# A change to a kernel

A Trainium2 kernel in raw Bass. Each change is traced through the code before it is run; then its result is given, and at the end why.

## The inputs

From the reference program:

~~~python
kernel_name = 'mk_adaln_d1_jaxref_r2_8c51b6'
~~~

The reference program's inputs, by name, type and shape:

~~~text
L0_attn_x: float32 [1, 8192, 512]
L0_attn_A: float32 [512, 16, 16]
L0_attn_Bm: float32 [512, 16]
L0_attn_Cm: float32 [512, 16]
L0_attn_Dm: float32 [512]
L0_attn_ln_w: float32 [512]
L0_attn_ln_b: float32 [512]
L0_attn_W_out: float32 [512, 512]
L0_attn_b_out: float32 [512]
L0_ffn_Win: float32 [512, 64]
L0_ffn_bin_: float32 [64]
L0_ffn_W1: float32 [64, 16]
L0_ffn_b1: float32 [64, 16]
L0_ffn_W2: float32 [64, 16]
L0_ffn_b2: float32 [64]
L0_ffn_Wout: float32 [64, 512]
L0_ffn_bout: float32 [512]
L0_c: float32 [1, 512]
L0_wmod: float32 [512, 3072]
~~~

## The kernel

This version passes the check below. Parts that the changes do not touch are left out, as marked.

~~~python
import numpy as np
import concourse.bass as bass
from concourse import mybir
from contextlib import ExitStack
P = 128
D = 512
T = 8192
NS = 16
L = P
NC = T // L
GC = P // NS
NG = D // GC
HALVES = 2
HG = NG // HALVES
HD = D // HALVES
OCT = HG // 8
LEVELS = 7
PW = L
LW = L // 2
H0 = L - NC
SCANS = 6
STEPS = LEVELS * OCT
SSTEPS = SCANS * OCT
HSTEPS = STEPS + SSTEPS
QB = D // P
M = 64
INNER = 16
EPS = 1e-5
TPS = 4
NT = NC // TPS
TPU = 2
NU = NC // TPU
UW = TPU * P
XS = 11
XF = 7
FP = 2
LAG = 6
BR = 32
RELU_RING = 4
XR = 14
XC = 6
CB = 8
NB = NC // CB
MOD_STEP = 8
LNB = 4
LNA = 8
BDR = 4
BW = 4 * NS
QD = range(0, P, BW)
def adaln_ssm_kernel(nc, x_in, A_in, Bm_in, Cm_in, Dm_in, lnw_in, lnb_in, Wo_in, bo_in,
                     Win_in, bin_in, W1_in, b1_in, W2_in, b2_in, Wout_in, bout_in, c_in, wmod_in, out):
    f32 = mybir.dt.float32
    bf16 = mybir.dt.bfloat16
    ALU = mybir.AluOpType
    ACT = mybir.ActivationFunctionType
    AX = mybir.AxisListType
    kscr = nc.dram_tensor("kernel_taps", [D, 2 * L], f32, kind="Internal").ap()
    x_t = x_in[0].rearrange("(c p) d -> p c d", p=P)
    out_t = out[0].rearrange("(c p) d -> p c d", p=P)
    ctx = ExitStack()
    with ctx:
        def sb(name, shape, dt=f32):
            return ctx.enter_context(nc.sbuf_tensor(name, shape, dt))
        def sem(name):
            return ctx.enter_context(nc.semaphore(name))
        XY = sb("XY", [P, NB, D // 2, CB, 2])
        def column(c):
            return XY[:, c // CB, :, c % CB, :]
        def rows_of(ap):
            return ap.rearrange("p (i a) -> p i a", a=2)
        def pair_of(i):
            return XY[:, :, i, :, :].rearrange("p b c a -> p b (c a)")
        def channel(d):
            return XY[:, :, d // 2, :, d % 2]
        def flat_block(b):
            return XY[:, b, :, :, :].rearrange("p i c a -> p (i c a)")
        A0 = sb("arenaA", [P, 8736])
        PV = A0[:, 0:HG * 144].rearrange("p (g w) -> p g w", w=144)
        WP = A0[:, 4608:4608 + HG * 129].rearrange("p (g w) -> p g w", w=129)
# ... lines 80 to 82 left out
        UR = C0[:, 4096:5120]
        ROWS = sb("ROWS", [P, 4, D])
        ident = sb("ident", [P, P])
        bcs = sb("bcs", [P, 256])
        mask8 = sb("mask8", [P, GC])
        par = sb("par", [P, 2])
        par4 = sb("par4", [P, 4])
        ST = sb("ST", [P, 3, NC])
        ccol = sb("ccol", [P, QB])
        DmT = sb("DmT", [P, QB])
        cbsb = sb("cbsb", [P, 2 * QB])
        lnwb = sb("lnwb", [P, 2 * QB])
        bs6 = sb("bs6", [P, 4, 6])
        half_neg = sb("half_neg", [P, 8])
        CA1, SA, GA, GB = (ROWS[:, i, :] for i in range(4))
        mean_x, rstd_x, nmr_x = (ST[:, i, :] for i in range(3))
        wm = [flat_block(4 + i // 2)[:, (i % 2) * 2048:(i % 2 + 1) * 2048].rearrange("p (k n) -> p k n", k=QB) for i in range(6)]
        crep = GB.rearrange("p (k m) -> p k m", k=4)
        bcn = bcs[:, 0:128]
        CST = bcs[:, 0:128]
        BCT = bcs[:, 128:256]
        CM = UR.rearrange("p (g c) -> p g c", c=4 * GC)
        Uring = C0[:, 5120:6144].rearrange("p (r w) -> p r w", r=2)
        ktz = C0[:, 6144:6656].rearrange("p (b w) -> p b w", b=2)
        BDH = UR.rearrange("p (r h c) -> p r h c", r=2, h=GC)
        Tring = C0[:, 5120:8192].rearrange("p (r h i) -> p r h i", r=3, h=GC)
        xst = [C0[:, 5120 + r * D:5120 + (r + 1) * D] for r in range(XC)]
        xst += [flat_block(NB - 1)[:, r * D:(r + 1) * D] for r in range(XR - XC)]
        def slot(c):
            return c % XR if c < NC - 2 else c - (NC - 2)
        def turn(c):
            return 16 * (c // XR + 1) if c < NC - 2 else 16 * ((NC - 3) // XR + 2)
        ktu = C0[:, 6656:6912].rearrange("p (b w) -> p b w", b=2)
        ktsa = C0[:, 6912:7168].rearrange("p (b w) -> p b w", b=2)
        kts = C0[:, 7168:7424]
        zT = A0[:, 0:2048].rearrange("p (r q t) -> p r q t", r=2, q=QB)
        x2T = A0[:, 2048:4096].rearrange("p (r q t) -> p r q t", r=2, q=QB)
        hatX = A0[:, 4096:5120].rearrange("p (t d) -> p t d", t=TPU)
        rr = A0[:, 5120:6144].rearrange("p (r t) -> p r t", r=RELU_RING)
        gS = GA.rearrange("p (r t) -> p r t", r=2)
        hatY = C0[:, 0:1024].rearrange("p (t d) -> p t d", t=TPU)
        xr = [C0[:, 1024 * i:1024 * (i + 1)].rearrange("p (t d) -> p t d", t=TPU) for i in (1, 4, 5, 6, 7)]
        xr += [A0[:, 1024 * i:1024 * (i + 1)].rearrange("p (t d) -> p t d", t=TPU) for i in (6, 7)]
# ... lines 126 to 140 left out
        SB = b1f[:, 128:192]
# ... lines 142 to 145 left out
        ffc = sb("ffc", [P, 3 * INNER + 4])
        W1c, b1c, W2c = (ffc[:, i * INNER:(i + 1) * INNER] for i in range(3))
        b2c, binc = ffc[:, 48:49], ffc[:, 49:50]
        bx6 = sb("bx6", [P, TPU, 6])
        mvy = sb("mvy", [P, TPS, 2])
        mvx = sb("mvx", [P, 2, TPU, 2])
        sy = sb("sy", [P, 2, 2, TPS])
        s2 = sb("s2", [P, 2, 2, TPU])
        PS = ctx.enter_context(nc.psum_tensor("PS", [P, 8, 512], f32))
        def pv_ps(r):
            return PS[:, 2 * r:2 * r + 2, :].rearrange("p b (s w) -> p (b s) w", w=128)
        def w_ps(r):
            return PS[:, 4 + r, :].rearrange("p (g w) -> p g w", w=64)
        S = {}
        for name in ("consts", "ident_r", "ld_c", "ld_bc", "ld_A", "ld_small", "silu_r", "crep_r", "mod_mm", "mod_ev",
                     "bct_mm", "bct_ev", "par_r", "pad_r", "v0_r", "w0_r",
                     "bn_r", "rst_r", "xh_r", "dchain", "pchain", "em_r", "pick_r", "cst_mm", "cst_ev", "parca_r", "suf_r",
                     "ksa_r", "ktt_mm", "ktt_ev", "yb_mm", "yb_ev", "sv_r",
                     "bdp_r", "bdt_r", "lvl_mm", "lvl_ev", "scan_h", "cm_r", "kz_r", "k_mm", "w128_mm", "w128_ev", "kt_r", "k_saved",
                     "ut_mm", "ut_ev", "u_mm", "u_ev", "bdh_r", "o_mm", "t_mm", "y_ev", "bz_r",
                     "ld_wo", "wo_tr", "wo_ev", "ld_w", "prep_r", "prep_mm",
                     "ty_mm", "gelu_r", "o1_mm", "x2_r", "yst", "yr_r", "yh_r", "x2st", "x2rs", "xh2_r", "tx_mm", "xT_r",
                     "s_mm", "relu_r", "ffn_r", "o2_mm", "x3_r", "xres_r"):
            S[name] = sem(name)
        ld_wm = [sem(f"ld_wm{j}") for j in range(6)]
        x_ld = [sem(f"x_ld{r}") for r in range(XR)]
        t_ld = [sem(f"t_ld{r}") for r in range(3)]
        xc_ld = [sem(f"xc_ld{r}") for r in range(XS)]
        x_st = [sem(f"x_st{r}") for r in range(XS)]
        MOD_ORDER = [1, 0, 4, 3, 2, 5]
        H_A, H_B = range(INNER // 2), range(INNER // 2, INNER)
        def tiles_of(n):
            return range(NC * n // STEPS, NC * (n + 1) // STEPS)
        block = ctx.enter_context(nc.Block())
        @block.sync
        def _(sp):
            with nc.allow_non_contiguous_dma(reason="columns of a few hundred elements"):
                sp.dma_start(ccol[:, :], c_in[0].rearrange("(k p) -> p k", p=P)).then_inc(S["ld_c"], 16)
                sp.dma_start(bcn[0:64, :], Bm_in.rearrange("(g c) n -> g (c n)", c=GC)).then_inc(S["ld_bc"], 16)
                sp.dma_start(bcn[64:128, :], Cm_in.rearrange("(g c) n -> g (c n)", c=GC)).then_inc(S["ld_bc"], 16)
                wv = wmod_in.rearrange("(k p) n -> p k n", p=P)
            Av = A_in.rearrange("(g c) n m -> (c n) g m", c=GC)
            def load_A(half):
                sp.dma_start(PV[:, :, PW:PW + NS], Av[:, half * HG:(half + 1) * HG, :]).then_inc(S["ld_A"], 16)
            load_A(0)
            with nc.allow_non_contiguous_dma(reason="columns of a few hundred elements"):
# ... lines 192 to 194 left out
            def load_x(c):
                if c >= XR:
                    sp.wait_ge(S["xh_r"], (c - XR if c < NC - 2 else NC - 8 + slot(c)) + 1)
                sp.dma_start(xst[slot(c)], x_t[:, c, :]).then_inc(x_ld[slot(c)], 16)
            for c in range(NC):
# ... lines 200 to 204 left out
            def load_last_weights(g):
                with nc.allow_non_contiguous_dma(reason="columns of a few hundred elements"):
                    if g == 1:
                        sp.wait_ge(S["lvl_mm"], HALVES * HSTEPS)
                        sp.dma_start(WoN, Wo_in.rearrange("(o p) d -> p o d", p=P)).then_inc(S["ld_wo"], 16)
                    if g == 4:
                        sp.dma_start(WinS[:, :, :], Win_in.rearrange("(q p) m -> p q m", p=P)).then_inc(S["ld_w"], 16)
                    if g in (5, 6):
                        rows = slice(64 * (g - 5), 64 * (g - 4))
                        for dst, src in ((W1c, W1_in), (b1c, b1_in), (W2c, W2_in)):
                            sp.dma_start(dst[rows, :], src).then_inc(S["ld_w"], 16)
                    if g in (7, 8):
                        rows = slice(64 * (g - 7), 64 * (g - 6))
                        sp.dma_start(b2c[rows, :], b2_in.rearrange("(m a) -> m a", a=1)).then_inc(S["ld_w"], 16)
                        sp.dma_start(binc[rows, :], bin_in.rearrange("(m a) -> m a", a=1)).then_inc(S["ld_w"], 16)
                    if g == 11:
                        sp.wait_ge(S["wo_tr"], QB)
                        sp.dma_start(b1row, bo_in.partition_broadcast(P)).then_inc(S["ld_w"], 16)
                        sp.dma_start(b2row, bout_in.partition_broadcast(P)).then_inc(S["ld_w"], 16)
                    if g in (12, 13):
                        sp.dma_start(WoutN[64 * (g - 12):64 * (g - 11), :], Wout_in).then_inc(S["ld_w"], 16)
            for half in range(HALVES):
                if half:
                    sp.wait_ge(S["o_mm"], half * HG)
                    sp.wait_ge(S["bdh_r"], half * HG)
                    load_A(half)
                sp.wait_ge(S["kt_r"], 2 * (half + 1))
                sp.dma_start(kscr[half * HD:(half + 1) * HD, :].rearrange("(b p) w -> p b w", p=P), ktz).then_inc(S["k_saved"], 16)
                sp.wait_ge(S["k_saved"], 16 * (half + 1))
                sp.wait_ge(S["u_mm"], 8 * (half + 1))
                sp.wait_ge(S["yb_mm"], half + 1)
                for g in range(HG):
                    n = half * HG + g
                    if n >= 3:
                        sp.wait_ge(S["t_mm"], n - 2)
                    row = (half * HG + g) * GC
                    src = bass.AP(kscr.tensor, row * 2 * L, [[1, P], [2 * L, GC], [1, L]])
                    sp.dma_start(Tring[:, n % 3, :, :], src).then_inc(t_ld[n % 3], 16)
                    if half == HALVES - 1:
                        load_last_weights(g)
            sp.wait_ge(S["t_mm"], NG)
            sp.wait_ge(S["bdh_r"], NG)
            def load_unit(u):
                sp.dma_start(xr[u % XS], x_t[:, u * TPU:(u + 1) * TPU, :]).then_inc(xc_ld[u % XS], 16)
            for u in range(XS):
                if u == 0:
                    sp.wait_ge(S["prep_r"], 2)
                if u == XF:
                    sp.wait_ge(S["yh_r"], CB)
                load_unit(u)
            for u in range(NU):
                b = u % XS
                sp.wait_ge(S["x3_r"], TPU * (u + 1))
                sp.dma_start(out_t[:, u * TPU:(u + 1) * TPU, :], xr[b]).then_inc(x_st[b], 16)
                if u + XS < NU:
                    sp.wait_ge(x_st[b], 16 * (u // XS + 1))
# ... lines 261 to 264 left out
        def _(gp):
            nch = [0]
            def chain(ins):
                nch[0] += 1
                ins.then_inc(S["pchain"], 1)
                gp.wait_ge(S["pchain"], nch[0])
            chain(gp.memset(ident[:, :], 0.0))
            gp.affine_select(out=ident[:, :], in_=ident[:, :], compare_op=ALU.not_equal, fill=1.0, base=0,
                             pattern=[[-1, P]], channel_multiplier=1).then_inc(S["ident_r"], 1)
            gp.memset(PV[:, :, PW - LW:PW - 1], 0.0).then_inc(S["pad_r"], 1)
            gp.memset(half_neg[:, :], -0.5).then_inc(S["consts"], 1)
            gp.memset(ones_bf[:, :], 1.0).then_inc(S["consts"], 1)
# ... lines 277 to 279 left out
            gp.affine_select(out=mask8[:, :], in_=mask8[:, :], compare_op=ALU.is_ge, fill=0.0, base=NS - 1,
                             pattern=[[NS, GC]], channel_multiplier=-1).then_inc(S["consts"], 1)
            gp.wait_ge(S["consts"], 3)
            def rstd_of(var, mean, rstd, nmr, w, done):
                chain(gp.tensor_scalar(rstd, var, EPS, 0.0, ALU.add, ALU.add))
                chain(gp.tensor_tensor(rstd, rstd, half_neg[:, 0:w], ALU.pow))
                chain(gp.tensor_tensor(nmr, mean, rstd, ALU.mult))
                gp.tensor_scalar(nmr, nmr, -1.0, 0.0, ALU.mult, ALU.add).then_inc(done, 1)
            def power_blocks(half, n):
                step = half * HSTEPS + n
                if n < OCT:
                    gp.wait_ge(S["ld_A"], 16 * (half + 1))
                else:
                    gp.wait_ge(S["lvl_ev"], step - OCT + 1)
                if step >= BDR:
                    gp.wait_ge(S["lvl_mm"], step - BDR + 1)
                    gp.wait_ge(S["bdt_r"], step - BDR + 1)
                src = PV[:, 8 * (n % OCT):8 * (n % OCT) + 8, PW:PW + NS].unsqueeze(2).to_broadcast([P, 8, 4, NS])
                msk = par4[:, :].unsqueeze(1).unsqueeze(3).to_broadcast([P, 8, 4, NS])
                gp.tensor_tensor(BDs[:, step % BDR, :, :].rearrange("p g (a m) -> p g a m", m=NS), src, msk,
                                 ALU.mult).then_inc(S["bdp_r"], 1)
            gp.wait_ge(S["par_r"], 6)
            for half in range(HALVES):
                base = half * HSTEPS
                for n in range(STEPS):
                    power_blocks(half, n)
                    if half == 0:
                        for c in tiles_of(n):
                            c1 = 0 if c == 0 else c + 2
                            if c1 % LNB == 0 and c1 < NC:
                                gp.wait_ge(S["bn_r"], c1 + LNB)
                                cc = slice(c1, c1 + LNB)
                                rstd_of(rstd_x[:, cc], mean_x[:, cc], rstd_x[:, cc], nmr_x[:, cc], LNB, S["rst_r"])
                    if half == 0 and n == STEPS - 4:
                        gp.wait_ge(S["cst_mm"], 1)
                        chain(gp.memset(suffix, 1.0))
                        gp.affine_select(out=suffix, in_=suffix, compare_op=ALU.is_ge, fill=0.0, base=0,
                                         pattern=[[-1, P]], channel_multiplier=1).then_inc(S["suf_r"], 1)
                    if n == STEPS - 2:
                        if half == 0:
                            gp.wait_ge(S["bct_ev"], 1)
                        else:
                            gp.wait_ge(S["o_mm"], half * HG)
                        chain(gp.memset(CM, 0.0))
                        for m in range(4):
                            cb = BCT[:, 64 + half * HG + m:64 + (half + 1) * HG:4].unsqueeze(2).to_broadcast([P, HG // 4, GC])
                            gp.tensor_tensor(CM[:, m::4, GC * m:GC * m + GC], cb,
                                             mask8[:, :].unsqueeze(1).to_broadcast([P, HG // 4, GC]), ALU.mult).then_inc(S["cm_r"], 1)
                if half == 0:
                    gp.wait_ge(S["xh_r"], NC)
                else:
                    gp.wait_ge(S["t_mm"], half * HG)
                gp.memset(ktz, 0.0).then_inc(S["kz_r"], 1)
                for i in range(OCT):
                    power_blocks(half, STEPS + i)
                gp.wait_ge(S["k_mm"], half + 1)
                gp.memset(BDH[:, :, :, 0:1], 0.0).then_inc(S["bz_r"], 1)
                for i in range(OCT, SSTEPS):
                    power_blocks(half, STEPS + i)
                for g in range(HG):
                    n = half * HG + g
                    if g % 8 == 0:
                        gp.wait_ge(S["scan_h"], half * SSTEPS + SSTEPS - OCT + g // 8 + 1)
                    if g >= 2:
                        gp.wait_ge(S["o_mm"], n - 1)
                    gp.tensor_tensor(BDH[:, g % 2, :, 1:NC], PV[:, g, H0:H0 + NC - 1].unsqueeze(1).to_broadcast([P, GC, NC - 1]),
                                     mask8[:, :].unsqueeze(2).to_broadcast([P, GC, NC - 1]), ALU.mult).then_inc(S["bdh_r"], 1)
            def rstd_y(v):
                gp.wait_ge(S["yst"], v + 1)
                if v >= 2:
                    gp.wait_ge(S["yh_r"], TPS * (v - 1))
                rstd_of(mvy[:, :, 1], mvy[:, :, 0], sy[:, v % 2, 0, :], sy[:, v % 2, 1, :], TPS, S["yr_r"])
            def residual(u):
                gp.wait_ge(xc_ld[u % XS], 16 * (u // XS + 1))
                for t in range(TPU):
                    c = TPU * u + t
                    chain(gp.tensor_scalar(tmp, xr[u % XS][:, t, :], rstd_x[:, c:c + 1], nmr_x[:, c:c + 1], ALU.mult, ALU.add))
                    chain(gp.tensor_tensor(tmp, tmp, Grow, ALU.mult))
                    gp.tensor_tensor(xr[u % XS][:, t, :], xr[u % XS][:, t, :], tmp, ALU.add).then_inc(S["xres_r"], 1)
                    gp.wait_ge(S["xres_r"], c + 1)
            gp.wait_ge(S["prep_r"], 2)
            rstd_y(0)
            residual(0)
            rstd_y(1)
            residual(1)
# ... lines 365 to 374 left out
        @block.scalar
        def _(act):
            act.wait_ge(S["ld_c"], 16)
            act.activation(ccol[:, :], ccol[:, :], ACT.Silu).then_inc(S["silu_r"], 1)
            act.wait_ge(S["bct_mm"], 1)
            act.activation(BCT, PS[:, 7, 0:128], ACT.Copy).then_inc(S["bct_ev"], 1)
            act.wait_ge(S["bct_ev"], 1)
            def normalise_x(c):
                act.wait_ge(S["rst_r"], c // LNB + 1)
                if c % CB == 0 and 4 <= c // CB < 7:
                    act.wait_ge(S["mod_mm"], 2 * (c // CB - 3))
                if c == NC - CB:
                    act.wait_ge(S["xh_r"], NC - CB)
                act.activation(column(c), rows_of(xst[slot(c)]), ACT.Identity, scale=rstd_x[:, c:c + 1],
                               bias=nmr_x[:, c:c + 1]).then_inc(S["xh_r"], 1)
            for half in range(HALVES):
                base = half * HSTEPS
                if half:
                    act.wait_ge(S["o_mm"], half * HG)
                    act.wait_ge(S["bdh_r"], half * HG)
                act.activation(PV[:, :, PW - 1], BCT[:, half * HG:(half + 1) * HG], ACT.Copy).then_inc(S["v0_r"], 1)
                act.activation(WP[:, :, L], BCT[:, 64 + half * HG:64 + (half + 1) * HG], ACT.Copy).then_inc(S["v0_r"], 1)
                for c in tiles_of(0) if half == 0 else ():
                    normalise_x(c)
                for n in range(STEPS):
                    if half == 0 and n + 1 < STEPS:
                        for c in tiles_of(n + 1):
                            normalise_x(c)
                    k, o, r, w = n // OCT, n % OCT, (base + n) % 2, 2 ** (n // OCT)
                    if half == 0 and n == STEPS - 4:
                        act.wait_ge(S["cst_mm"], 1)
                        act.activation(CST, PS[:, 6, 0:128], ACT.Copy).then_inc(S["cst_ev"], 1)
                    act.wait_ge(S["lvl_mm"], base + n + 1)
                    act.activation(PV[:, 8 * o:8 * o + 8, PW:PW + NS], pv_ps(r)[:, :, LW:LW + NS], ACT.Copy)
                    act.activation(PV[:, 8 * o:8 * o + 8, PW - 2 * w:PW - w], pv_ps(r)[:, :, LW - w:LW], ACT.Copy)
                    act.activation(WP[:, 8 * o:8 * o + 8, L + 1 - 2 * w:L + 1 - w], w_ps(r)[:, :, LW - w:LW], ACT.Copy).then_inc(S["lvl_ev"], 1)
                act.wait_ge(S["w128_mm"], half + 1)
                act.activation(WP[:, :, 0], PS[:, 5, 0:HG], ACT.Copy).then_inc(S["w128_ev"], 1)
                for q in range(8):
                    n = 8 * half + q
                    act.wait_ge(S["ut_mm"], n + 1)
                    if q >= 2:
                        act.wait_ge(S["u_mm"], n - 1)
                    elif half:
                        act.wait_ge(S["t_mm"], half * HG)
                    act.activation(Uring[:, q % 2, :], PS[:, 6 + q % 2, :], ACT.Copy).then_inc(S["ut_ev"], 1)
                    if q == 5:
                        act.wait_ge(S["ktt_mm"], half + 1)
                        act.activation(kts, PS[:, 4, HD:2 * HD], ACT.Copy).then_inc(S["ktt_ev"], 1)
                act.wait_ge(S["yb_mm"], half + 1)
                act.wait_ge(S["sv_r"], half + 1)
                act.activation(PV[:, :, 0:GC], PS[:, 5, HD:2 * HD].rearrange("p (g h) -> p g h", h=GC), ACT.Copy).then_inc(S["yb_ev"], 1)
                for i in range(SSTEPS):
                    k, o, n = i // OCT, i % OCT, base + STEPS + i
                    r = n % 2
                    act.wait_ge(S["lvl_mm"], n + 1)
                    act.activation(PV[:, 8 * o:8 * o + 8, PW:PW + NS], pv_ps(r)[:, :, NC:NC + NS], ACT.Copy).then_inc(S["lvl_ev"], 1)
            def yhat(u):
                v = u * TPU // TPS
                act.wait_ge(S["yr_r"], v + 1)
                if u >= 1:
                    act.wait_ge(S["ty_mm"], 2 * u)
                for t in range(TPU):
                    i = (u * TPU + t) % TPS
                    act.activation(rows_of(hatY[:, t, :]), column(u * TPU + t), ACT.Identity, scale=sy[:, v % 2, 0, i:i + 1],
                                   bias=sy[:, v % 2, 1, i:i + 1]).then_inc(S["yh_r"], 1)
            def gelu(u, b):
                if u >= 2 and b == 0:
                    act.wait_ge(S["o1_mm"], TPU * (u - 1))
                act.wait_ge(S["ty_mm"], 2 * u + b + 1)
                for q in (2 * b, 2 * b + 1):
                    act.activation(zT[:, u % 2, q, :].rearrange("p (t i) -> p t i", i=P),
                                   PS[:, b, (q % 2) * UW:(q % 2 + 1) * UW].rearrange("p (t i) -> p t i", i=P)[:, :, ::-1],
                                   ACT.Gelu, scale=lnwb[:, q:q + 1], bias=lnwb[:, QB + q:QB + q + 1]).then_inc(S["gelu_r"], 1)
            def xhat2(u):
                act.wait_ge(S["x2rs"], u + 1)
                if u >= 1:
                    act.wait_ge(S["tx_mm"], 2 * u)
                for t in range(TPU):
                    act.activation(hatX[:, t, :], xr[u % XS][:, t, :], ACT.Identity, scale=s2[:, u % 2, 0, t:t + 1],
                                   bias=s2[:, u % 2, 1, t:t + 1]).then_inc(S["xh2_r"], 1)
            def x2_columns(u):
                if u >= 2:
                    act.wait_ge(S["s_mm"], u - 1)
                for b in range(2):
                    act.wait_ge(S["tx_mm"], 2 * u + b + 1)
                    act.activation(x2T[:, u % 2, 2 * b:2 * b + 2, :].rearrange("p q t -> p (q t)"), PS[:, b, :],
                                   ACT.Copy).then_inc(S["xT_r"], 1)
            def relus(p, hs):
                act.wait_ge(S["s_mm"], FP * (p + 1))
                for h in hs:
                    n = INNER * p + h
                    if n >= RELU_RING:
                        act.wait_ge(S["ffn_r"], n - RELU_RING + 1)
                    act.activation(rr[:, h % RELU_RING, :], PS[:, 5, 0:FP * P], ACT.Relu, scale=W1c[:, h:h + 1],
                                   bias=b1c[:, h:h + 1]).then_inc(S["relu_r"], 1)
# ... lines 471 to 492 left out
        def _(dve):
            nch = [0]
            def chain(ins):
                nch[0] += 1
                ins.then_inc(S["dchain"], 1)
                dve.wait_ge(S["dchain"], nch[0])
            dve.memset(WP[:, :, L + 1 - LW:L], 0.0).then_inc(S["pad_r"], 1)
            dve.wait_ge(S["silu_r"], 1)
            dve.tensor_copy(crep, ccol[:, :].unsqueeze(2).to_broadcast([P, QB, P])).then_inc(S["crep_r"], 1)
            dve.wait_ge(S["consts"], 3)
            for e in range(2):
                dve.reduce_sum(par[:, e:e + 1], mask8[:, e::2], AX.X).then_inc(S["par_r"], 1)
            for e in range(4):
                dve.reduce_sum(par4[:, e:e + 1], mask8[:, e::4], AX.X).then_inc(S["par_r"], 1)
            dve.wait_ge(S["par_r"], 6)
            dve.reduce_sum(em[:, 0:GC], ident[:, :].rearrange("p (j c) -> p c j", c=GC), AX.X).then_inc(S["em_r"], 1)
            dve.reduce_sum(em[:, GC:], ident[:, :].rearrange("p (j c) -> p j c", c=GC), AX.X).then_inc(S["em_r"], 1)
            dve.wait_ge(S["em_r"], 2)
            dve.tensor_copy(spread.rearrange("p (c n) -> p c n", n=NS), em[:, 0:GC].unsqueeze(2).to_broadcast([P, GC, NS])).then_inc(S["pick_r"], 1)
            def mod_rows(which):
                for i in which:
# ... lines 514 to 523 left out
                    elif j in (2, 5):
# ... lines 525 to 528 left out
                        ins = dve.scalar_tensor_tensor(out=row, in0=sgn, scalar=-1.0, in1=row, op0=ALU.add, op1=ALU.mult)
                        ins.then_inc(S["mod_ev"], 1)
                        dve.wait_ge(S["mod_ev"], i + 1)
                    else:
# ... lines 533 to 537 left out
                        if j == 4:
                            chain(ins)
                            ins = dve.tensor_scalar(dst, dst, 1.0, None, ALU.add)
                        ins.then_inc(S["mod_ev"], 1)
                        dve.wait_ge(S["mod_ev"], i + 1)
            def stats_x(c):
                dve.wait_ge(x_ld[slot(c)], turn(c))
                if c >= 4:
                    dve.wait_ge(S["bn_r"], c - 3)
                chain(dve.bn_stats(bs6[:, c % 4, :], xst[slot(c)]))
                dve.bn_aggr(ST[:, 0:2, c], bs6[:, c % 4, :]).then_inc(S["bn_r"], 1)
            def power_mats(half, n):
                step = half * HSTEPS + n
                if step >= BDR:
                    dve.wait_ge(S["lvl_mm"], step - BDR + 1)
                dve.wait_ge(S["bdp_r"], step + 1)
                dve.transpose(BDTs[:, step % BDR, :, :], BDs[:, step % BDR, :, :]).then_inc(S["bdt_r"], 1)
            def y_out(n, g):
                dve.wait_ge(S["t_mm"], n + 1)
                if g == 0:
                    dve.wait_ge(S["yb_ev"], n // HG + 1)
                i = n * GC // 2
                for a in range(2):
                    dst = XY[:, :, i:i + GC // 2, :, a].rearrange("p b i c -> p i b c")
                    src = PS[:, g % 4, :].rearrange("p (i a b c) -> p a i b c", a=2, b=NB, c=CB)[:, a, :, :, :]
                    row = PV[:, g, a:GC:2].unsqueeze(2).unsqueeze(3).to_broadcast([P, GC // 2, NB, CB])
                    ins = dve.tensor_tensor(dst, src, row, ALU.add)
                ins.then_inc(S["y_ev"], 1)
            def split_row(row, dst, k):
                up = PS[:, 7, :]
                if k < 2:
                    chain(dve.tensor_copy(part, row))
                    chain(dve.tensor_copy(up, part))
                    chain(dve.scalar_tensor_tensor(out=row, in0=up, scalar=em[:, k:k + 1], in1=row, op0=ALU.mult, op1=ALU.add))
                else:
                    chain(dve.tensor_scalar(dst, row, em[:, 2:3], None, ALU.mult))
# ... lines 574 to 604 left out
            for half in range(HALVES):
                base = half * HSTEPS
                for n in range(STEPS):
# ... lines 608 to 611 left out
                    if half == 0:
# ... lines 613 to 617 left out
                        if n == MOD_STEP + 12:
                            dve.tensor_tensor(picked.rearrange("p (s j) -> p s j", j=NS), casa[:, :].unsqueeze(2).to_broadcast([P, 2 * QB, NS]),
                                              em[:, GC:].unsqueeze(1).to_broadcast([P, 2 * QB, NS]), ALU.mult).then_inc(S["pick_r"], 1)
                for i in range(OCT):
                    power_mats(half, STEPS + i)
# ... lines 623 to 639 left out
                    dve.tensor_scalar(ktz[:, b, 0:L], ktu[:, b, :], casa[:, 2 * half + b:2 * half + b + 1], None, ALU.mult).then_inc(S["kt_r"], 1)
                for b in range(2):
                    dve.tensor_scalar(ktsa[:, b, :], ktu[:, b, :], casa[:, QB + 2 * half + b:QB + 2 * half + b + 1], None,
                                      ALU.mult).then_inc(S["ksa_r"], 1)
                dve.wait_ge(S["parca_r"], 2)
                dve.wait_ge(S["sv_r"], half + 1)
                for q in range(8):
                    n = 8 * half + q
                    dve.wait_ge(S["u_mm"], n + 1)
                    ps = PS[:, q % 4, :].rearrange("p (g c a) -> p g a c", g=4, a=2)
                    for i in range(4):
# ... lines 651 to 654 left out
                    for i in range(4):
                        g = half * HG + 4 * q + i
                        st = PV[:, 4 * q + i, H0:H0 + NC]
                        ins = dve.scalar_tensor_tensor(out=st, in0=ps[:, i, 1, :], scalar=parca[:, 1, g:g + 1], in1=st, op0=ALU.mult,
                                                       op1=ALU.add)
                    ins.then_inc(S["u_ev"], 1)
                dve.wait_ge(S["u_ev"], 8 * (half + 1))
                for i in range(SSTEPS):
# ... lines 663 to 668 left out
                for g in range(HG):
                    if half == HALVES - 1 and 7 <= g < 7 + QB:
                        q = g - 7
                        dve.wait_ge(S["wo_tr"], q + 1)
                        dve.tensor_tensor(WoT[:, q, :], PS[:, 6 + q % 2, :], GA, ALU.mult).then_inc(S["wo_ev"], 1)
                    y_out(half * HG + g, g)
                    if half == HALVES - 1:
                        last_weights(g)
            def y_stats(v, ts):
# ... lines 678 to 682 left out
                if ts[-1] == TPS - 1:
# ... lines 684 to 686 left out
                    for t in range(TPS):
                        ins = dve.bn_aggr(mvy[:, t, :], bs6[:, t, :])
                    ins.then_inc(S["yst"], 1)
            def first_residual(u, t):
                n = TPU * u + t
# ... lines 692 to 699 left out
                if t < TPU - 1:
                    nch[0] += 1
                    ins.then_inc(S["dchain"], 1)
                    return
                chain(ins)
                if u >= 2:
                    dve.wait_ge(S["x2rs"], u - 1)
                for i in range(TPU):
                    ins = dve.bn_aggr(mvx[:, u % 2, i, :], bx6[:, i, :])
                ins.then_inc(S["x2st"], 1)
            def ffn(p, hs):
                g = PS[:, 4, 0:FP * P]
                for h in hs:
# ... lines 713 to 718 left out
                    else:
# ... lines 720 to 722 left out
                        ins = dve.scalar_tensor_tensor(out=dst, in0=rr[:, h % RELU_RING, :], scalar=W2c[:, h:h + 1],
                                                       in1=g, op0=ALU.mult, op1=ALU.add)
                    ins.then_inc(S["ffn_r"], 1)
            def second_residual(u):
                for t in range(TPU):
                    n = TPU * u + t
                    x3 = xr[u % XS][:, t, :]
                    dve.wait_ge(S["o2_mm"], n + 1)
                    dve.wait_ge(S["xh2_r"], n + 1)
                    dve.tensor_tensor(x3, x3, PS[:, 6 + t, :], ALU.add).then_inc(S["x3_r"], 1)
            dve.wait_ge(S["y_ev"], NG)
            y_stats(0, range(TPS))
            y_stats(1, range(TPS))
# ... lines 736 to 752 left out
        def _(pe):
# ... lines 754 to 758 left out
            def mod_row(i):
                j = MOD_ORDER[i]
                pe.wait_ge(ld_wm[j], 16)
                if i:
                    pe.wait_ge(S["mod_ev"], i)
                for k in range(QB):
                    mm = pe.matmul(PS[:, 6 + i % 2, :], crep[:, k, :], wm[i][:, k, :], start=(k == 0), stop=(k == QB - 1))
                mm.then_inc(S["mod_mm"], 1)
            for half in range(HALVES):
# ... lines 768 to 770 left out
                if half:
                    pe.wait_ge(S["y_ev"], half * HG)
                for n in range(STEPS):
                    o, r = n % OCT, (base + n) % 2
# ... lines 775 to 777 left out
                    if half == 0 and n == STEPS - 6:
                        pe.wait_ge(S["pick_r"], 2)
                        pe.matmul(PS[:, 6, 0:128], spread, picked, start=True, stop=True).then_inc(S["cst_mm"], 1)
                    pe.wait_ge(S["bdt_r"], base + n + 1)
                    if base + n >= 2:
                        pe.wait_ge(S["lvl_ev"], base + n - 1)
                    for j in range(8):
                        g = 8 * o + j
# ... lines 786 to 788 left out
                        for e in QD:
                            mm = pe.matmul(w_ps(r)[e:e + BW, j, 0:LW], BDs[e:e + BW, b, j, :], WP[e:e + BW, g, L + 1 - LW:L + 1],
                                           start=True, stop=True)
                    mm.then_inc(S["lvl_mm"], 1)
                pe.wait_ge(S["lvl_ev"], base + STEPS)
                pe.wait_ge(S["cm_r"], 4 * (half + 1))
                for b in range(2):
                    for m in range(4):
                        for e in range(4):
                            g = (4 * b + e) * 4 + m
                            mm = pe.matmul(PS[32 * e:32 * e + 32, 4, b * P:(b + 1) * P], CM[:, g, :], PV[:, g, 0:L],
                                           start=(m == 0), stop=(m == 3))
                mm.then_inc(S["k_mm"], 1)
                pe.wait_ge(S["bdt_r"], base + STEPS + OCT)
                for g in range(HG):
                    for e in QD:
                        mm = pe.matmul(PS[e:e + BW, 5, g:g + 1], BDs[e:e + BW, (base + STEPS + g // 8) % BDR, g % 8, :],
                                       WP[e:e + BW, g, L:L + 1], start=True, stop=True)
                mm.then_inc(S["w128_mm"], 1)
                def input_mats(q):
                    n = 8 * half + q
                    if q >= 2:
                        pe.wait_ge(S["ut_ev"], n - 1)
                    for i in range(4):
                        mm = pe.transpose(PS[:, 6 + q % 2, i * P:(i + 1) * P], PV[:, 4 * q + i, 0:L], ident[:, :])
                    mm.then_inc(S["ut_mm"], 1)
                if half == 0:
                    pe.wait_ge(S["cst_ev"], 1)
                    pe.wait_ge(S["xh_r"], NC)
                input_mats(0)
                for q in range(8):
# ... lines 820 to 825 left out
                    for i in range(4):
                        for e in range(4):
                            d = (half * HG + 4 * q + i) * GC + 2 * e
                            mm = pe.matmul(PS[32 * e:32 * e + 32, q % 4, i * P:(i + 1) * P],
                                           Uring[:, q % 2, i * P + 32 * e:i * P + 32 * e + 32], pair_of(d // 2),
                                           start=True, stop=True)
                    mm.then_inc(S["u_mm"], 1)
                    if q == 4:
                        pe.wait_ge(S["ksa_r"], 2 * (half + 1))
# ... lines 835 to 838 left out
                pe.wait_ge(S["suf_r"], 1)
                pe.matmul(PS[:, 5, HD:2 * HD], suffix, kts, start=True, stop=True).then_inc(S["yb_mm"], 1)
                pe.wait_ge(S["u_ev"], 8 * half + 6)
                for i in range(SSTEPS):
                    k, o, n = i // OCT, i % OCT, base + STEPS + i
                    pe.wait_ge(S["bdt_r"], n + 1)
                    if i == 1:
                        pe.wait_ge(S["u_ev"], 8 * (half + 1))
                    if i >= 2:
                        pe.wait_ge(S["scan_h"], half * SSTEPS + i - 1)
                    for j in range(8):
                        g = 8 * o + j
                        for e in QD:
                            mm = pe.matmul(pv_ps(n % 2)[e:e + BW, j, 0:NS + NC], BDTs[e:e + BW, n % BDR, j, :],
                                           PV[e:e + BW, g, H0:PW + NS], start=True, stop=True)
                    mm.then_inc(S["lvl_mm"], 1)
                pe.wait_ge(S["scan_h"], (half + 1) * SSTEPS)
                pe.wait_ge(S["w128_ev"], half + 1)
                for g in range(HG):
                    n = half * HG + g
                    if half == HALVES - 1 and 6 <= g < 6 + QB:
                        q = g - 6
                        pe.wait_ge(S["ld_wo"], 16)
                        if q >= 2:
                            pe.wait_ge(S["wo_ev"], q - 1)
                        for o in range(QB):
                            mm = pe.transpose(PS[:, 6 + q % 2, o * P:(o + 1) * P], WoN[:, o, q * P:(q + 1) * P], ident[:, :])
                        mm.then_inc(S["wo_tr"], 1)
                    if half == HALVES - 1 and g == 18:
                        pe.wait_ge(S["ld_w"], 16 * 15)
                        for r in range(2):
                            for q in range(QB):
                                mm = pe.matmul(PS[64 * r:64 * r + 64, 5, 0:1], WinS[:, q, :], cbsb[:, 4 + q:5 + q], start=(q == 0), stop=(q == QB - 1))
                        mm.then_inc(S["prep_mm"], 1)
                    if g >= 4:
                        pe.wait_ge(S["y_ev"], n - 3)
                    pe.wait_ge(S["bdh_r"], n + 1)
                    if g == 0:
                        pe.wait_ge(S["bz_r"], half + 1)
                    pe.matmul(PS[:, g % 4, :], WP[:, g, 0:L], BDH[:, g % 2, :, :], start=True, stop=False,
                              skip_group_check=True).then_inc(S["o_mm"], 1)
                    pe.wait_ge(t_ld[n % 3], 16 * (n // 3 + 1))
                    for h in range(GC):
                        for a in range(0, P, 64):
                            mm = pe.matmul(PS[a:a + 64, g % 4, h * NC:(h + 1) * NC], Tring[:, n % 3, h, a:a + 64], channel(n * GC + h),
                                           start=False, stop=(h == GC - 1), skip_group_check=True)
                    mm.then_inc(S["t_mm"], 1)
            pe.wait_ge(S["wo_ev"], QB)
            pe.wait_ge(S["y_ev"], NG)
            pe.wait_ge(S["prep_r"], 2)
            def t_y(u, b):
                pe.wait_ge(S["yh_r"], TPU * (u + 1))
                if u >= 3:
                    pe.wait_ge(S["xT_r"], 2 * (u - 3) + b + 1)
                elif u >= 1:
                    pe.wait_ge(S["gelu_r"], QB * (u - 1) + 2 * (b + 1))
                for q in (2 * b, 2 * b + 1):
                    for t in range(TPU):
                        i = (q % 2) * UW + t * P
                        mm = pe.transpose(PS[:, b, i:i + P], hatY[:, t, q * P:(q + 1) * P], ident[:, :])
                mm.then_inc(S["ty_mm"], 1)
            def out1(u, t, qs):
                n = TPU * u + t
                if t == 1 and qs[0] == 0 and u >= 1:
                    pe.wait_ge(S["x2_r"], n - TPU + 1)
                for q in qs:
                    if t == 0 and q % 2 == 0:
                        pe.wait_ge(S["gelu_r"], QB * u + q + 2)
                    mm = pe.matmul(PS[:, 2 + t, :], zT[:, u % 2, q, t * P:(t + 1) * P], WoT[:, q, :], start=(q == 0 and t == 1),
                                   stop=(q == QB - 1))
                if qs[-1] == QB - 1:
                    mm.then_inc(S["o1_mm"], 1)
            def bias_pair(u):
                if u >= 0:
                    pe.matmul(PS[:, 3, :], ones_bf[0:BR, :], bias1[0:BR, :], start=False, stop=False)
                if u + 1 < NU:
                    if u >= 0:
                        pe.wait_ge(S["x2_r"], TPU * u + 1)
                    pe.matmul(PS[:, 2, :], ones_bf[BR:2 * BR, :], bias1[BR:2 * BR, :], start=True, stop=False)
            def t_x(u, b):
                pe.wait_ge(S["xh2_r"], TPU * (u + 1))
                if u + 2 < NU:
                    pe.wait_ge(S["gelu_r"], QB * (u + 2) + 2 * (b + 1))
                else:
                    pe.wait_ge(S["xT_r"], 2 * (u - 1) + b + 1)
                for q in (2 * b, 2 * b + 1):
                    for t in range(TPU):
                        i = (q % 2) * UW + t * P
                        mm = pe.transpose(PS[:, b, i:i + P], hatX[:, t, q * P:(q + 1) * P], ident[:, :])
                mm.then_inc(S["tx_mm"], 1)
            def s_prod(u):
                pe.wait_ge(S["xT_r"], 2 * (u + 1))
                if u >= FP:
                    pe.wait_ge(S["relu_r"], INNER * (u // FP))
                for q in range(QB):
                    for t in range(TPU):
                        mm = pe.matmul(PS[M * t:M * t + M, 5, (u % FP) * P:(u % FP + 1) * P], WinS[:, q, :],
                                       x2T[:, u % 2, q, t * P:(t + 1) * P], start=(q == 0), stop=(q == QB - 1))
                mm.then_inc(S["s_mm"], 1)
            def out2(u):
                pe.wait_ge(S["ffn_r"], INNER * (u // FP + 1))
                if u >= 1:
                    pe.wait_ge(S["x3_r"], TPU * u)
                for t in range(TPU):
                    pe.matmul(PS[:, 6 + t, :], gS[M * t:M * t + M, (u // FP) % 2, (u % FP) * P:(u % FP + 1) * P],
                              WoutS[M * t:M * t + M, :], start=True, stop=False)
                for t in range(TPU):
                    r = BR * t
                    pe.matmul(PS[:, 6 + t, :], ones_bf[r:r + BR, :], bias2[r:r + BR, :], start=False, stop=True).then_inc(S["o2_mm"], 1)
            t_y(0, 0)
            t_y(0, 1)
            bias_pair(-1)
            for u in range(NU + LAG):
# ... lines 952 to 968 left out
                if w % 2 == 0 and 2 <= w <= NU:
                    s_prod(w - 2)
                    s_prod(w - 1)
def scan_add(dve, S, PV, pv_ps, half, base, i, ALU):
    k, o, n = i // OCT, i % OCT, base + STEPS + i
    w = 2 ** k
    dve.wait_ge(S["lvl_ev"], n + 1)
    st = PV[:, 8 * o:8 * o + 8, H0 + w:H0 + NC]
    dve.tensor_tensor(st, st, pv_ps(n % 2)[:, :, 0:NC - w], ALU.add).then_inc(S["scan_h"], 1)
_INS = ['L0_attn_x', 'L0_attn_A', 'L0_attn_Bm', 'L0_attn_Cm', 'L0_attn_Dm', 'L0_attn_ln_w', 'L0_attn_ln_b',
        'L0_attn_W_out', 'L0_attn_b_out', 'L0_ffn_Win', 'L0_ffn_bin_', 'L0_ffn_W1', 'L0_ffn_b1', 'L0_ffn_W2',
        'L0_ffn_b2', 'L0_ffn_Wout', 'L0_ffn_bout', 'L0_c', 'L0_wmod']
def kernel(**inputs):
# ... lines 982 to 987 left out
    for name in _INS:
        a = _np.ascontiguousarray(inputs[name])
        arrays[f"in_{name}"] = a
        args.append(nc.dram_tensor(f"in_{name}", a.shape, _mybir.dt.from_np(a.dtype), kind="ExternalInput").ap())
    res = nc.dram_tensor("out_0", (1, T, D), _mybir.dt.float32, kind="ExternalOutput").ap()
# ... lines 993 to 996 left out
~~~

## The check

Each version is built for the chip and then run in the instruction-level simulator with its race detector on. The run must end, and the outputs must be finite and agree with the reference within bounds. A version can fail by a data race, a semaphore race, a deadlock, NaN or inf, wrong values, a read of memory that it has not written, or a refusal by the build. The simulator fills memory that was never written with NaN and refuses most reads of bytes that still belong to an earlier tile.

## Change 1, to the kernel above

~~~diff
--- before.py
+++ after.py
@@ -43,6 +43,7 @@
 NB = NC // CB
 MOD_STEP = 8
 LNB = 4
+KS = 16
 LNA = 8
 BDR = 4
 BW = 4 * NS
@@ -104,7 +105,7 @@
         CM = UR.rearrange("p (g c) -> p g c", c=4 * GC)
         Uring = C0[:, 5120:6144].rearrange("p (r w) -> p r w", r=2)
         ktz = C0[:, 6144:6656].rearrange("p (b w) -> p b w", b=2)
-        BDH = UR.rearrange("p (r h c) -> p r h c", r=2, h=GC)
+        BDH = UR.rearrange("p (r h c) -> p r h c", r=4, h=4)
         Tring = C0[:, 5120:8192].rearrange("p (r h i) -> p r h i", r=3, h=GC)
         xst = [C0[:, 5120 + r * D:5120 + (r + 1) * D] for r in range(XC)]
         xst += [flat_block(NB - 1)[:, r * D:(r + 1) * D] for r in range(XR - XC)]
@@ -161,7 +162,7 @@
                      "bct_mm", "bct_ev", "par_r", "pad_r", "v0_r", "w0_r",
                      "bn_r", "rst_r", "xh_r", "dchain", "pchain", "em_r", "pick_r", "cst_mm", "cst_ev", "parca_r", "suf_r",
                      "ksa_r", "ktt_mm", "ktt_ev", "yb_mm", "yb_ev", "sv_r",
-                     "bdp_r", "bdt_r", "lvl_mm", "lvl_ev", "scan_h", "cm_r", "kz_r", "k_mm", "w128_mm", "w128_ev", "kt_r", "k_saved",
+                     "bdp_r", "bdt_r", "lvl_mm", "lvl_ev", "scan_h", "cm_r", "kz_r", "tz_r", "k_mm", "w128_mm", "w128_ev", "kt_r", "k_saved",
                      "ut_mm", "ut_ev", "u_mm", "u_ev", "bdh_r", "o_mm", "t_mm", "y_ev", "bz_r",
                      "ld_wo", "wo_tr", "wo_ev", "ld_w", "prep_r", "prep_mm",
                      "ty_mm", "gelu_r", "o1_mm", "x2_r", "yst", "yr_r", "yh_r", "x2st", "x2rs", "xh2_r", "tx_mm", "xT_r",
@@ -225,21 +226,23 @@
                         sp.dma_start(WoutN[64 * (g - 12):64 * (g - 11), :], Wout_in).then_inc(S["ld_w"], 16)
             for half in range(HALVES):
                 if half:
-                    sp.wait_ge(S["o_mm"], half * HG)
+                    sp.wait_ge(S["o_mm"], 2 * half * HG)
                     sp.wait_ge(S["bdh_r"], half * HG)
                     load_A(half)
                 sp.wait_ge(S["kt_r"], 2 * (half + 1))
                 sp.dma_start(kscr[half * HD:(half + 1) * HD, :].rearrange("(b p) w -> p b w", p=P), ktz).then_inc(S["k_saved"], 16)
-                sp.wait_ge(S["k_saved"], 16 * (half + 1))
+                sp.wait_ge(S["k_saved"], KS * (half + 1))
                 sp.wait_ge(S["u_mm"], 8 * (half + 1))
-                sp.wait_ge(S["yb_mm"], half + 1)
+                sp.wait_ge(S["tz_r"], half + 1)
                 for g in range(HG):
                     n = half * HG + g
                     if n >= 3:
                         sp.wait_ge(S["t_mm"], n - 2)
                     row = (half * HG + g) * GC
-                    src = bass.AP(kscr.tensor, row * 2 * L, [[1, P], [2 * L, GC], [1, L]])
-                    sp.dma_start(Tring[:, n % 3, :, :], src).then_inc(t_ld[n % 3], 16)
+                    upper = bass.AP(kscr.tensor, row * 2 * L, [[1, M], [2 * L, GC], [1, L]])
+                    lower = bass.AP(kscr.tensor, row * 2 * L + M, [[1, M], [2 * L, GC], [1, M]])
+                    sp.dma_start(Tring[0:M, n % 3, :, :], upper).then_inc(t_ld[n % 3], 16)
+                    sp.dma_start(Tring[M:P, n % 3, :, 0:M], lower).then_inc(t_ld[n % 3], 16)
                     if half == HALVES - 1:
                         load_last_weights(g)
             sp.wait_ge(S["t_mm"], NG)
@@ -319,7 +322,7 @@
                         if half == 0:
                             gp.wait_ge(S["bct_ev"], 1)
                         else:
-                            gp.wait_ge(S["o_mm"], half * HG)
+                            gp.wait_ge(S["o_mm"], 2 * half * HG)
                         chain(gp.memset(CM, 0.0))
                         for m in range(4):
                             cb = BCT[:, 64 + half * HG + m:64 + (half + 1) * HG:4].unsqueeze(2).to_broadcast([P, HG // 4, GC])
@@ -336,14 +339,21 @@
                 gp.memset(BDH[:, :, :, 0:1], 0.0).then_inc(S["bz_r"], 1)
                 for i in range(OCT, SSTEPS):
                     power_blocks(half, STEPS + i)
+                    if i == SSTEPS // 2:
+                        gp.wait_ge(S["k_saved"], KS * (half + 1))
+                        gp.wait_ge(S["u_mm"], 8 * (half + 1))
+                        gp.wait_ge(S["yb_mm"], half + 1)
+                        for r in range(3):
+                            ins = gp.memset(Tring[:, r, :, M:L], 0.0)
+                        ins.then_inc(S["tz_r"], 1)
                 for g in range(HG):
                     n = half * HG + g
                     if g % 8 == 0:
                         gp.wait_ge(S["scan_h"], half * SSTEPS + SSTEPS - OCT + g // 8 + 1)
-                    if g >= 2:
-                        gp.wait_ge(S["o_mm"], n - 1)
-                    gp.tensor_tensor(BDH[:, g % 2, :, 1:NC], PV[:, g, H0:H0 + NC - 1].unsqueeze(1).to_broadcast([P, GC, NC - 1]),
-                                     mask8[:, :].unsqueeze(2).to_broadcast([P, GC, NC - 1]), ALU.mult).then_inc(S["bdh_r"], 1)
+                    if g >= 4:
+                        gp.wait_ge(S["o_mm"], 4 * ((n - 4) // 2 + 1))
+                    gp.tensor_tensor(BDH[:, g % 4, :, 1:NC], PV[:, g, H0:H0 + NC - 1].unsqueeze(1).to_broadcast([P, 4, NC - 1]),
+                                     par4[:, :].unsqueeze(2).to_broadcast([P, 4, NC - 1]), ALU.mult).then_inc(S["bdh_r"], 1)
             def rstd_y(v):
                 gp.wait_ge(S["yst"], v + 1)
                 if v >= 2:
@@ -390,7 +400,7 @@
             for half in range(HALVES):
                 base = half * HSTEPS
                 if half:
-                    act.wait_ge(S["o_mm"], half * HG)
+                    act.wait_ge(S["o_mm"], 2 * half * HG)
                     act.wait_ge(S["bdh_r"], half * HG)
                 act.activation(PV[:, :, PW - 1], BCT[:, half * HG:(half + 1) * HG], ACT.Copy).then_inc(S["v0_r"], 1)
                 act.activation(WP[:, :, L], BCT[:, 64 + half * HG:64 + (half + 1) * HG], ACT.Copy).then_inc(S["v0_r"], 1)
@@ -870,14 +880,22 @@
                             for q in range(QB):
                                 mm = pe.matmul(PS[64 * r:64 * r + 64, 5, 0:1], WinS[:, q, :], cbsb[:, 4 + q:5 + q], start=(q == 0), stop=(q == QB - 1))
                         mm.then_inc(S["prep_mm"], 1)
-                    if g >= 4:
-                        pe.wait_ge(S["y_ev"], n - 3)
-                    pe.wait_ge(S["bdh_r"], n + 1)
                     if g == 0:
                         pe.wait_ge(S["bz_r"], half + 1)
-                    pe.matmul(PS[:, g % 4, :], WP[:, g, 0:L], BDH[:, g % 2, :, :], start=True, stop=False,
-                              skip_group_check=True).then_inc(S["o_mm"], 1)
-                    pe.wait_ge(t_ld[n % 3], 16 * (n // 3 + 1))
+                        pe.wait_ge(S["tz_r"], half + 1)
+                    if g % 2 == 0:
+                        if g >= 4:
+                            pe.wait_ge(S["y_ev"], n - 2)
+                        pe.wait_ge(S["bdh_r"], n + 2)
+                        for i in range(2):
+                            if i:
+                                pe.wait_ge(S["o_mm"], 2 * n + 2)
+                            for e in range(2):
+                                gi, ci = g + e, slice(256 * (i ^ e), 256 * (i ^ e) + 256)
+                                ri = slice(BW * (i ^ e), BW * (i ^ e) + BW)
+                                pe.matmul(PS[:, gi % 4, ci], WP[ri, gi, 0:L], BDH[ri, gi % 4, :, :], start=(i == 0), stop=False,
+                                          skip_group_check=True).then_inc(S["o_mm"], 1)
+                    pe.wait_ge(t_ld[n % 3], 32 * (n // 3 + 1))
                     for h in range(GC):
                         for a in range(0, P, 64):
                             mm = pe.matmul(PS[a:a + 64, g % 4, h * NC:(h + 1) * NC], Tring[:, n % 3, h, a:a + 64], channel(n * GC + h),
~~~

### Trace

1. Hunks in order.
- `KS = 16` is added.
- `BDH` becomes `r=4, h=4` over `UR`.
- Semaphore `tz_r` is added.
- SP: the `o_mm` wait is doubled, `k_saved` uses `KS`, `yb_mm` becomes `tz_r`, and the Tring load splits into `upper` and `lower`, both on `t_ld[n % 3]`.
- gp: the CM wait is doubled. A memset of `Tring[:, r, :, M:L]` is added inside the scan loop. BDH gets four slots, masked by `par4`.
- ACT: the `o_mm` wait is doubled.
- PE: output matmuls are done in pairs of groups, split into two row halves, four `o_mm` increments a pair. The `t_ld` count is 32 a turn.

2. BDH size: 4·4·64 = 1024 columns, exactly `UR = C0[:, 4096:5120]`. Each slot is [P, 4, 64]. The write is 63 columns from 1, and `BDH[:, :, :, 0:1]` zeroes column 0 of all 16 strips. Every byte a matmul reads is written.

3. Does `par4` select the right channel? `par4[:, e]` sums `mask8[:, e::4]`, so it is 1 where the channel (p // 16) mod 4 equals e. Rows 0-63 hold channels 0-3 and rows 64-127 hold channels 4-7. The matmul with `ri` at 64x writes `ci` at 256x, which is channels 4x to 4x+3 times 64 chunks. Terms dropped from the old product were zeros. `par_r >= 6` was waited for by gp before its loops, so `par4` is ready.

4. PE pair, n=0: i=0 writes bank 0 columns 0-255 from rows 0-63, and bank 1 columns 256-511 from rows 64-127, both `start=True`. i=1 waits `o_mm >= 2`, then writes bank 0 columns 256-511 from rows 64-127 and bank 1 columns 0-255 from rows 0-63, `start=False`. Does i=1 add to stale data? The Trainium skill (PSUM) says a first_mm clears the bits of the whole 2 KiB bank over the written quadrants, here all four. The other 256 columns have clear bits and are overwritten. The first half's data is untouched by the clear. The later `Tring` matmuls find all bits set and add.

5. Row tiles in one bank: the PSUM page forbids different row tiles accessing one bank at once. In each i the two tiles go to different banks. Between i=0 and i=1, `pe.wait_ge(S["o_mm"], 2 * n + 2)` drains both. Before pair n the count is 2n (n=0: 0, n=2: 4, n=62: 124), so 2n+2 means exactly that both i=0 products are complete. The `Tring` matmuls after i=1 use all 128 rows, so they are not a disjoint row tile beside the one in flight: they need the rows it occupies. Matmuls start and complete in program order by the tensor page. That closes it.

6. Operands: lhsT [64, 128] and rhs [64, 4, 64] start at the same partition, 0 or 64; the output is [128, 256] fp32 in one bank. These are legal.

7. Bank reuse: pair n, n+1 takes the banks of n-4 and n-3. `y_ev >= n-2` means groups through n-3 are evacuated. At g=4 the wait is 2, so groups 0 and 1; at g=30 of half 1 (n=62) it is 60, groups through 59. For g<4 the banks 0-3 were last used by scans, closed by `scan_h >= (half+1)*SSTEPS`, with `scan_add` itself after `lvl_ev`.

8. BDH ring: g=4 waits `4*((4-4)//2+1)` = 4, pair 0 complete; g=5 gives 4; g=6 gives 8. n=36 gives 68, and pair 32/33 ends at 2·34 = 68. n=63 gives 4·30 = 120, pair 58/59 complete, and slot 63%4=3 was last n=59. For g<4 of half 1, the CM wait of 64 covers all half-0 reads, and `k_mm` precedes the BDH writes over CM. PE needs `bdh_r >= n+2` while gp for n+1 waits only on pair n-4: no cycle.

9. Remaining `o_mm` waits: SP, gp and ACT at half 1 all ask 64, the full half-0 count. DVE enters half 1 only after its `y_out` calls, each behind `t_mm`, which follows the output products in PE order. Some lines there are left out, but that order holds anyway.

10. Tring values: before, element (p, h, i) is `kscr[row+h, p+i]`. `ktz` has taps in 0:L and zeros in L:2L. For p≥64 and i≥64, p+i≥128, so zero. `upper` covers p 0-63, i 0-127, highest offset 190. `lower` starts at +64 with i 0-63, highest 190. Shapes [64,8,128] and [64,8,64] match their destinations. The remaining quarter comes from the memset.

11. Does that quarter stay zero? `lower` never touches columns M:L of rows 64-127, and `upper` only rows 0-63. Between halves Uring, ktz and ktu overwrite parts, but the memset is repeated in half 1.

12. Is the memset early for other users of C0 5120:8192? It waits `k_saved` (ktz read by the DMA), `u_mm` 8 (Uring) and `yb_mm` (kts). ktsa is read before `ktt_mm`, which ACT awaited before kts. ktu's readers end at `ksa_r`, awaited by PE at q=4. xst ended with `xh_r >= NC`, awaited by gp. In half 1, `t_mm >= 32` was awaited by gp before the ktz memset, so old Tring reads are over. These are the waits that SP had for the same bytes.

13. Only the third memset increments `tz_r`. Does it cover the first two? The GPSIMD page says each core starts instruction N+1 after finishing its share of N, and completion needs all eight cores' writes drained. So the third's completion follows all earlier shares. SP waits `tz_r` before `upper`, PE waits it at g=0 before reading the quarter.

14. Deadlock at i=12: gp has issued step 40 for scans. `power_blocks` at i=12 already waited `lvl_ev` for scan step 8, so PE is past `u_mm` and `yb_mm`. `k_saved` needs SP, which waits only `kt_r` from DVE, done before DVE's scans. Nothing there needs `tz_r`. i=12 lies in range(4, 24), so `tz_r` reaches 1 and 2.

Correction: the step issued at i=12 is STEPS+12 = 40 in half 0 and 92 in half 1; the argument is unchanged.

15. `t_ld`: two DMAs of 16 per turn, and the slot's next pair is issued after `t_mm >= n-2`. n=0 waits 32, n=32 waits 352 = 32·11 (n=2,5,...,32 is 11 turns), n=63 waits 704 = 32·22. Full counts are needed, so no partial mixing satisfies a wait.

16. Weight loads: PE at g=8 waits `wo_ev >= 1`; DVE does it at g=7 after `y_out` of g=6, already produced. g=9 waits 2, which DVE reaches after g=7's product. SP at g=11 waits `wo_tr` 4, issued by PE at g=9 before its `t_ld` wait. g=18 waits 15 loads: 1+6+4+2+2 = 15. The interior of `last_weights` is left out and unchanged.

17. No fault stands. The riskiest new access is the `start=False` second-half write by another row tile into the bank of the first, closed by `pe.wait_ge(S["o_mm"], 2 * n + 2)` and the bank-wide bit clear. Second is the persistent zero quarter of Tring, closed by `tz_r`. The forecast is a pass.

Verdict before the run: it passes the check (chance of passing: 87 in 100).

### Result

The version passed the check. It also gave the right result on a Trainium2 chip.

## Why change 1 passed

A near version failed with a data race:

~~~text
RaceCondition: Serialization hazard (Pool instruction with Q7 core 4 writing SBUF partitions 64-79 then Pool instruction with Q7 core 0 writing SBUF partitions 64-79): the earlier instruction is Pool instruction #138 and engine Pool is only synchronized with Pool instructions through #135 when the current instruction issues; two Q7 cores both reading, or both writing, the same 16 SBUF partitions at the same time can corrupt data and hang the Pool engine (seen on trn2 hardware). Make the Pool engine wait for the earlier instruction's completion before it issues the current one.
Earlier instruction:
[cut]
~~~

From that version to this one:

~~~diff
--- before.py
+++ after.py
@@ -234,5 +234,5 @@
                 sp.wait_ge(S["k_saved"], KS * (half + 1))
                 sp.wait_ge(S["u_mm"], 8 * (half + 1))
-                sp.wait_ge(S["yb_mm"], half + 1)
+                sp.wait_ge(S["tz_r"], half + 1)
                 for g in range(HG):
                     n = half * HG + g
@@ -340,10 +340,11 @@
                 for i in range(OCT, SSTEPS):
                     power_blocks(half, STEPS + i)
-                gp.wait_ge(S["k_saved"], KS * (half + 1))
-                gp.wait_ge(S["u_mm"], 8 * (half + 1))
-                gp.wait_ge(S["yb_mm"], half + 1)
-                for r in range(3):
-                    ins = gp.memset(Tring[M:P, r, :, M:L], 0.0)
-                ins.then_inc(S["tz_r"], 1)
+                    if i == SSTEPS // 2:
+                        gp.wait_ge(S["k_saved"], KS * (half + 1))
+                        gp.wait_ge(S["u_mm"], 8 * (half + 1))
+                        gp.wait_ge(S["yb_mm"], half + 1)
+                        for r in range(3):
+                            ins = gp.memset(Tring[:, r, :, M:L], 0.0)
+                        ins.then_inc(S["tz_r"], 1)
                 for g in range(HG):
                     n = half * HG + g
~~~

The easiest place to break is the new Pool memset of the Tring quarter. The near version wrote `gp.memset(Tring[M:P, r, :, M:L], 0.0)`, which starts at partition 64. A Pool instruction's Q7 cores count from its start partition (a settled fact), so core 0 takes partitions 64-79 there. In a full-width instruction, core 4 takes them. The message names that pair, core 4 writing and then core 0 writing, with Pool synchronized only through #135 when #138 is the earlier one. Likely #138 is a `power_blocks` product and the later one is the first memset, which came right after that loop.

The passing line, `gp.memset(Tring[:, r, :, M:L], 0.0)`, starts at 0 like its printed Pool neighbours. Each core then keeps its own partitions, wherever in the loop the block stands. That the move to `i == SSTEPS // 2` alone would not remove the hazard is not run.

The wider memset also clears rows 0-63 of columns M:L, which `upper` loads. SP therefore waits `tz_r` in place of `yb_mm`. The memset itself waits `k_saved`, `u_mm` and `yb_mm` for the earlier users of those bytes. PE waits `tz_r` before its first read of the half.

The split output products are held by `pe.wait_ge(S["o_mm"], 2 * n + 2)` between the two row halves of a bank.

The trace in hindsight. Steps 12 and 13 carry the forecast for the memset, and steps 4 and 5 for the split products. Step 13 tied completion to all eight cores and placed SP and PE behind `tz_r`, but no step asked from which partition the cores are counted, the point on which the near version failed.

Step 14 is false in "SP, which waits only `kt_r`": in half 1 SP also waits `o_mm` 64 and `bdh_r` 32 before it, and in half 0 the group loop waits `t_mm`. These are met by half 0's work, so no cycle arises.

Step 12's "ktsa is read before `ktt_mm`" rests on left-out PE lines. The run settles the doubts over the row split and the zero quarter.

To carry over. When a Pool instruction is added on a partition slice, compare its start partition with its Pool neighbours': where the two cover the same 16 partitions and both read or both write them, different starts put two Q7 cores on those partitions unless a completion wait or an explicit drain separates them. If the slice is widened to avoid this, recheck who else writes the added rows.
